# A change to a kernel

A Trainium2 kernel in raw Bass. Each change is traced through the code before it is run; then its result is given, and at the end why.

## The inputs

From the reference program:

~~~python
kernel_name = 'mk_adj_resnorm_d1_adj_r2_7bb461'
_drawn_inputs = setup_inputs
def setup_inputs(seed: int=0):
    np.random.seed(seed)
    _w = jnp.asarray
    def _rec_inputs():
        import jax
        import jax.numpy as jnp
        _gk = jax.random.key(seed)
        x = 7.22e-05 + 1 * jax.random.normal(jax.random.fold_in(_gk, 1), (16, 512, 512), jnp.float32)
        _w = (1.0 + jnp.arange(512, dtype=jnp.float32)) ** (-0.5)
        _w = _w / _w.mean()
        _pij = jnp.clip(0.0078125 * _w[:, None] * _w[None, :], 0.0, 1.0)
        _a = jax.random.uniform(jax.random.fold_in(_gk, 2), (512, 512)) < _pij
        _a = jnp.logical_or(_a, jnp.eye(512, dtype=bool))
        _af = _a.astype(jnp.float32)
        adj = _af
        return (x, adj)
    x, adj = _rec_inputs()
    def _L0_gnn_setup():
        import jax, jax.numpy as jnp
        import numpy as np
        EPS = 1e-08
        def _row_stochastic_causal(A, causal_mask):
            A = A * causal_mask
            deg = jnp.maximum(A.sum(axis=-1, keepdims=True), EPS)
            return A / deg
        key = jax.random.key(seed)
        k = jax.random.split(key, 5)
        B, N, D = (4, 1024, 512)
        s = 1.0 / np.sqrt(D)
        h = jax.random.normal(k[0], (B, N, D), dtype=jnp.float32)
        W_lang = jax.random.normal(k[1], (D, D), dtype=jnp.float32) * s
        W_grav = jax.random.normal(k[2], (D, D), dtype=jnp.float32) * s
        W_V = jax.random.normal(k[3], (D, D), dtype=jnp.float32) * s
        W_O = jax.random.normal(k[4], (D, D), dtype=jnp.float32) * s
        causal_mask = jnp.tril(jnp.ones((N, N), dtype=jnp.float32))
        gate_logit = jnp.zeros((), jnp.float32)
        log_sigma = jnp.zeros((), jnp.float32)
        return {'h': h, 'causal_mask': causal_mask, 'W_lang': W_lang, 'W_grav': W_grav, 'W_V': W_V, 'W_O': W_O, 'gate_logit': gate_logit, 'log_sigma': log_sigma}
    _L0_gnn_all = _L0_gnn_setup()
    _L0_gnn_in = {k: v for k, v in _L0_gnn_all.items() if k in ('W_lang', 'W_grav', 'W_V', 'W_O', 'gate_logit', 'log_sigma')}
    del _L0_gnn_all
    return {'x': x, 'adj': adj, 'L0_gnn_W_lang': _L0_gnn_in['W_lang'], 'L0_gnn_W_grav': _L0_gnn_in['W_grav'], 'L0_gnn_W_V': _L0_gnn_in['W_V'], 'L0_gnn_W_O': _L0_gnn_in['W_O'], 'L0_gnn_gate_logit': _L0_gnn_in['gate_logit'], 'L0_gnn_log_sigma': _L0_gnn_in['log_sigma']}
def setup_inputs(seed=0):
    import zlib
    import numpy as np
    out = dict(_drawn_inputs(seed))
    spreads = {}
    factors = {}
    for name, (base, spread) in spreads.items():
        noise = np.random.default_rng([zlib.crc32(name.encode()), seed]).standard_normal(out[name].shape)
        drawn = base * np.exp(spread * noise) if base else spread * noise
        out[name] = jnp.asarray(drawn.astype(out[name].dtype))
    for name, factor in factors.items():
        out[name] = (out[name] * factor).astype(out[name].dtype)
    return out
~~~

## The kernel

This version passes the check below. Parts that the changes do not touch are left out, as marked.

~~~python
from contextlib import ExitStack
import concourse.bass as bass
from concourse import mybir
ALU = mybir.AluOpType
ACT = mybir.ActivationFunctionType
F32 = mybir.dt.float32
F32R = mybir.dt.float32r
P = 128
EPS_DEG = 1e-8
EPS_NORM = 1e-8
EPS_LN = 1e-5
RING = 4
Q = 32
WARM_UP = 10
G_BLOCKS = [(0, 1, 2), (1, 2, 3), (2, 3), (0, 3)]
OFF_BLOCKS = [(i, j) for i in range(4) for j in G_BLOCKS[i] if j != i]
START = [(kind, k) for k in range(4) for kind in ("xT", "wgT")] + [("wlT", k) for k in range(4)]
PROLOGUE = ([("zg", k) for k in range(4)] + [("zl", k) for k in range(3)] + [("wvo", k) for k in range(4)]
            + [("zl", 3)] + [("u", k) for k in range(4)])
BATCH = ([("zg", 1, 0), ("hsq", 0, 0), ("zg", 1, 1), ("zg", 1, 2), ("zg", 1, 3), ("zl", 1, 0), ("r", 0, 0),
          ("zl", 1, 1), ("zl", 1, 2), ("zl", 1, 3), ("u", 1, 0), ("u", 1, 1), ("u", 1, 2),
          ("u", 1, 3), ("out", 0, 0), ("out", 0, 1), ("out", 0, 2),
          ("out", 0, 3)])
LAST = (BATCH[:10]
        + [("u", 1, 0), ("kT", 0, 0), ("kT", 0, 1), ("out", 0, 0), ("hsq", 1, 0), ("kT", 0, 2), ("kT", 0, 3),
           ("out", 0, 1), ("out", 0, 2), ("r", 1, 0), ("u", 1, 1), ("u", 1, 2), ("u", 1, 3), ("kT", 1, 0),
           ("out", 0, 3), ("kT", 1, 1), ("out", 1, 0), ("kT", 1, 2), ("out", 1, 1), ("kT", 1, 3), ("out", 1, 2),
           ("out", 1, 3)])
SPLIT = ("zg", "zl", "u", "kT")
assert len(BATCH) % 2 == 0
def splits(tiles):
    return [t for t in tiles if t[0] in SPLIT]
class Stream:
    def __init__(self, names, tiles, split, first):
        self.place = {t: n for n, t in enumerate(names)}
        self.place_split = {t: n for n, t in enumerate(splits(names))}
        self.tiles, self.split, self.first = tiles, split, first
    def number(self, name):
        return self.tiles + self.place[name]
    def upto(self, name):
        return self.tiles + (self.place[name] + 1)
    def split_upto(self, name):
        return self.split + (self.place_split[name] + 1)
    def bank(self, name):
        return (self.first + self.place[name]) % RING
def graph_attention(nc, x, adj, w_lang, w_grav, w_v, w_o, gate_logit, log_sigma, out):
    B, N, D = x.shape
    T = N // P
    QN = P // Q
# ... lines 50 to 54 left out
    x_blocks = x.rearrange("b (c j) (k a i) -> b a j k c i", j=Q, k=T, i=Q)
    w_o_blocks = w_o.rearrange("(c j) (k a i) -> a j k c i", j=Q, k=T, i=Q)
    def natural(w):
        return w.rearrange("(t p) d -> p t d", p=P)
    with ExitStack() as ctx:
        def sb(name, shape, dt=F32):
            return ctx.enter_context(nc.sbuf_tensor(name, shape, dt))
        def sem(name):
            return ctx.enter_context(nc.semaphore(name))
        def hi_lo(name):
            return sb(name + "_hi", [P, T, D], F32R), sb(name + "_lo", [P, T, D], F32R)
        wgT, wlT, wvo = hi_lo("wgT"), hi_lo("wlT"), hi_lo("wvo")
        xT, zg, zl, kT = hi_lo("xT"), hi_lo("zg"), hi_lo("zl"), hi_lo("kT")
        u = [hi_lo("u_even"), hi_lo("u_odd")]
        xb = sb("xb", [P, T, N])
        whole = sb("whole", [P, 2, N])
        y = sb("y", [P, T, D])
        ag = sb("ag", [P, T, N])
        al = sb("al", [P, T, N])
        mask = sb("mask", [P, T, N])
        mask_r = sb("mask_r", [P, T, N])
        off = sb("off", [P, len(OFF_BLOCKS), P])
# ... lines 77 to 79 left out
        hsq = sb("hsq", [P, T])
        nsq = sb("nsq", [P, T])
# ... lines 82 to 102 left out
        g_bank = [ctx.enter_context(nc.psum_tensor(f"g_bank{i}", [P, N], F32)) for i in range(T)]
        ring = [ctx.enter_context(nc.psum_tensor(f"ring{i}", [P, N], F32)) for i in range(RING)]
        xb_loaded, y_loaded, stored = sem("xb_loaded"), sem("y_loaded"), sem("stored")
# ... lines 106 to 115 left out
        whole_transposed, whole_hi, whole_split = sem("whole_transposed"), sem("whole_hi"), sem("whole_split")
        stream_ready, hi_written, evacuated = sem("stream_ready"), sem("hi_written"), sem("evacuated")
        gg_rows, gg_diag, gg_off, gg_full = sem("gg_rows"), sem("gg_diag"), sem("gg_off"), sem("gg_full")
        gl_rows, gl_diag, gl_off, gl_full = sem("gl_rows"), sem("gl_diag"), sem("gl_off"), sem("gl_full")
# ... lines 120 to 123 left out
        al_masked, k_ready = sem("al_masked"), sem("k_ready")
        deg_step = sem("deg_step")
        DEG_G, DEG_ALL = 3, 7
        kT_turned, kT_hi_written, kT_split = sem("kT_turned"), sem("kT_hi_written"), sem("kT_split")
        bn_written, moments, var_ready, rstd_ready, y_done = (
            sem("bn_written"), sem("moments"), sem("var_ready"), sem("rstd_ready"), sem("y_done"))
        block = ctx.enter_context(nc.Block())
        def all_batches(engine, batch, last_two):
            per, per_split = len(BATCH), len(splits(BATCH))
            with engine.Fori(0, (B - 2) // 2) as pair:
                for parity in range(2):
                    b = pair * 2 + parity
                    batch(b, parity, Stream(BATCH, b * per + n_pro, b * per_split + n_pro, parity * per % RING))
            b = B - 2
            last_two(b, Stream(LAST, b * per + n_pro, b * per_split + n_pro, 0))
        @block.sync
        def _(sp):
            def load_blocks(tile, blocks, loaded):
                for a in range(QN):
                    sp.dma_start(tile[a * Q:(a + 1) * Q, :, :].rearrange("j k (c i) -> j k c i", i=Q),
                                 blocks[a]).then_inc(loaded, 16)
            def store_rows(b, rows=y):
                for i in range(T):
                    sp.wait_ge(y_done, b * T + (i + 1))
                    sp.dma_start(out_rows[b][i], rows[:, i, :]).then_inc(stored, 16)
            def load_residual(b):
                sp.wait_ge(stored, b * (16 * T))
                sp.dma_start(y[:, :, :], x_rows[b]).then_inc(y_loaded, 16)
            for k in range(T):
                sp.dma_start(y[:, :, k * P:(k + 1) * P], x_rows[0][:, :, k * P:(k + 1) * P])\
                    .then_inc(x0_loaded[k], 16)
            sp.dma_start(wl_nat[:, :, :], natural(w_lang)).then_inc(wl_loaded, 16)
            sp.dma_start(wv_nat[:, :, :], natural(w_v)).then_inc(wv_loaded, 16)
            load_blocks(wo_blocks, w_o_blocks, wo_loaded)
            sp.dma_start(gate_in, gate_logit.to_broadcast([P, 1])).then_inc(scalars_loaded, 16)
            sp.dma_start(sig_in, log_sigma.to_broadcast([P, 1])).then_inc(scalars_loaded, 16)
            sp.dma_start(mask[:, :, :], natural(adj)).then_inc(adj_loaded, 16)
            sp.wait_ge(wv_split, T)
            load_blocks(xb, x_blocks[1], xb_loaded)
            def batch(b, parity, stream):
                sp.wait_ge(whole_transposed, b * T + 2 * T)
                load_blocks(xb, x_blocks[b + 2], xb_loaded)
                store_rows(b)
                load_residual(b + 1)
            def last_two(b, stream):
                sp.wait_ge(whole_transposed, b * T + 2 * T)
                sp.dma_start(y_last[:, :, :], x_rows[b + 1]).then_inc(y_last_loaded, 16)
                store_rows(b)
                store_rows(b + 1, y_last)
            all_batches(sp, batch, last_two)
            sp.wait_ge(stored, 16 * T * B)
        @block.tensor
        def _(pe):
            def claim_bank(n):
                if not isinstance(n, int) or n >= RING:
                    pe.wait_ge(evacuated, n - (RING - 1))
            def transposed(bank, blocks):
                for j, blk in enumerate(blocks):
                    last = nc.tensor.transpose(bank[:, j * P:(j + 1) * P], blk, ident[:, :])
                return last
# ... lines 184 to 188 left out
            def product(psum, left, right):
                for k in range(T):
                    last = product_step(psum, left, right, k)
                return last
            def column_block(pair, i):
                return lambda k: tuple(t[:, k, i * P:(i + 1) * P] for t in pair)
            def whole_row(pair):
                return lambda k: tuple(t[:, k, :] for t in pair)
            def project(bank, kind, i):
                if kind == "zg":
                    last = product(bank[:, :], column_block(wgT, i), whole_row(xT))
                elif kind == "zl":
                    last = product(bank[:, :], column_block(wlT, i), whole_row(xT))
                else:
                    last = product(bank[:, :], column_block(xT, i), whole_row(wvo))
                last.then_inc(stream_ready, 1)
# ... lines 205 to 211 left out
            def mirror(full):
                for s, (i, j) in enumerate(OFF_BLOCKS):
                    last = nc.tensor.transpose(g_bank[j][:, i * P:(i + 1) * P], off[:, s, :], ident[:, :])
                last.then_inc(full, 1)
# ... lines 216 to 262 left out
            class Steps:
                def __init__(self, b, stream):
                    self.b, self.stream = b, stream
                def begin(self, name):
                    claim_bank(self.stream.number(name))
                    return ring[self.stream.bank(name)]
                def gram_g(self, db, row_tiles=range(T)):
                    for i in row_tiles:
                        gram_row(zg, i, gg_rows)
                def gram_l(self, db):
                    for i in range(T):
                        pe.wait_ge(exp_arg, (self.b + db) * T + (i + 1))
                        gram_row(zl, i, gl_rows)
                def mirror_g(self, db):
                    pe.wait_ge(gg_off, (self.b + db) * T + T)
                    mirror(gg_full)
                    pe.wait_ge(hsq_widened, (self.b + db) + 1)
                    self.column_as_rows("hsq", db, hsq_wide)
                def mirror_l(self, db):
                    pe.wait_ge(gl_off, (self.b + db) * T + T)
                    mirror(gl_full)
                def r_as_rows(self, db):
                    pe.wait_ge(r_widened, (self.b + db) + 1)
                    self.column_as_rows("r", db, r_wide)
                def column_as_rows(self, kind, db, wide):
                    bank = self.begin((kind, db, 0))
                    nc.tensor.transpose(bank[:, 0:P], wide[:, :, :].rearrange("p s t -> p (s t)"), ident[:, :])\
                        .then_inc(stream_ready, 1)
                def project(self, kind, i):
                    bank = self.begin((kind, 1, i))
                    if (kind, i) == ("zg", 0):
                        pe.wait_ge(whole_split, self.b * T + 2 * T)
                    project(bank, kind, i)
                def transpose_k(self, db, i):
                    bank = self.begin(("kT", db, i))
                    pe.wait_ge(k_ready, (self.b + db) * T + (i + 1))
                    transposed(bank, [al[:, i, j * P:(j + 1) * P] for j in range(T)]).then_inc(stream_ready, 1)
                def transpose_whole_k(self):
                    for i in range(T):
                        pe.wait_ge(k_ready, self.b * T + (i + 1))
                        transposed(g_bank[i], [al[:, i, j * P:(j + 1) * P] for j in range(T)]).then_inc(kT_turned, 1)
                def aggregate(self, db, i, parity):
                    bank = self.begin(("out", db, i))
                    if ("kT", db, i) in self.stream.place:
                        pe.wait_ge(evacuated, self.stream.upto(("kT", db, i)))
                    else:
                        pe.wait_ge(kT_split, self.b * T + (i + 1))
                    kT_i = [t[:, i, :].rearrange("p (k n) -> p k n", n=P) for t in kT]
                    product(bank[:, :], lambda k: tuple(t[:, k, :] for t in kT_i), whole_row(u[parity]))\
                        .then_inc(stream_ready, 1)
            def batch(b, parity, stream):
                s = Steps(b, stream)
                s.gram_g(0)
                s.project("zg", 0)
                s.mirror_g(0)
                for i in range(1, T):
                    s.project("zg", i)
                s.gram_l(0)
                s.project("zl", 0)
                s.mirror_l(0)
                s.r_as_rows(0)
                for i in range(1, T):
                    s.project("zl", i)
                for i in range(3):
                    s.project("u", i)
                s.transpose_whole_k()
                s.project("u", 3)
                for i in range(T):
                    s.aggregate(0, i, parity)
            def last_two(b, stream):
                s = Steps(b, stream)
                s.gram_g(0)
                s.project("zg", 0)
                s.mirror_g(0)
                for i in range(1, T):
                    s.project("zg", i)
                s.gram_l(0)
                s.project("zl", 0)
                s.mirror_l(0)
                s.r_as_rows(0)
                for i in range(1, T):
                    s.project("zl", i)
                s.project("u", 0)
                pe.wait_ge(evacuated, stream.upto(("zg", 1, T - 1)))
                pe.wait_ge(al_masked, b * T + T)
                s.gram_g(1, range(T - 1))
                s.transpose_k(0, 0)
                s.gram_g(1, [T - 1])
                s.transpose_k(0, 1)
                s.aggregate(0, 0, 0)
                s.mirror_g(1)
                s.transpose_k(0, 2)
                s.transpose_k(0, 3)
                s.aggregate(0, 1, 0)
                s.gram_l(1)
                s.aggregate(0, 2, 0)
                s.r_as_rows(1)
                s.mirror_l(1)
                s.project("u", 1)
                s.project("u", 2)
                s.project("u", 3)
                s.transpose_k(1, 0)
                s.aggregate(0, 3, 0)
                s.transpose_k(1, 1)
                pe.wait_ge(evacuated, stream.upto(("u", 1, T - 1)))
                for i in range(T):
                    s.aggregate(1, i, 1)
                    if i + 2 < T:
                        s.transpose_k(1, i + 2)
            all_batches(pe, batch, last_two)
        @block.scalar
        def _(act):
# ... lines 375 to 379 left out
            def split_hi(bank, ready, pair, i):
                act.wait_ge(stream_ready, ready)
                nc.scalar.activation(pair[0][:, i, :], bank[:, :], ACT.Copy).then_inc(hi_written, 1)
            def whole_hi_part(b, k, pair):
                act.wait_ge(whole_transposed, b * T + (k + 1))
                nc.scalar.activation(pair[0][:, k, :], whole[:, k % 2, :], ACT.Copy).then_inc(whole_hi, 1)
# ... lines 386 to 404 left out
            class Steps:
                def __init__(self, b, stream):
                    self.b, self.stream = b, stream
                def hi(self, kind, db, i, pair):
                    name = (kind, db, i)
                    split_hi(ring[self.stream.bank(name)], self.stream.upto(name), pair, i)
                def hi_k(self, i):
                    act.wait_ge(kT_turned, self.b * T + (i + 1))
                    nc.scalar.activation(kT[0][:, i, :], g_bank[i][:, :], ACT.Copy).then_inc(kT_hi_written, 1)
                def copy_off(self, db, diag_read, done, row_tiles=range(T)):
                    for i in row_tiles:
                        mine = [s for s, (a, _) in enumerate(OFF_BLOCKS) if a == i]
                        j0 = OFF_BLOCKS[mine[0]][1]
                        act.wait_ge(diag_read, (self.b + db) * T + (i + 1))
                        nc.scalar.activation(off[:, mine[0]:mine[-1] + 1, :],
                                             g_bank[i][:, j0 * P:(j0 + len(mine)) * P]
                                             .rearrange("p (c n) -> p c n", n=P), ACT.Copy).then_inc(done, 1)
                def widen(self, db, ready, count, col, wide, done):
                    act.wait_ge(ready, count)
                    nc.scalar.activation(wide[:, :, :], col[:, :].unsqueeze(1).to_broadcast([P, P // T, T]),
                                         ACT.Copy).then_inc(done, 1)
                def widen_hsq(self, db):
                    self.widen(db, gg_diag, (self.b + db) * T + T, hsq, hsq_wide, hsq_widened)
                def widen_r(self, db):
                    self.widen(db, r_ready, (self.b + db) + 1, r, r_wide, r_widened)
                def exp(self, db, i):
                    act.wait_ge(exp_arg, (self.b + db) * T + (i + 1))
                    nc.scalar.activation(ag[:, i, :], ag[:, i, :], ACT.Exp, scale=inv_sigma2).then_inc(exp_done, 1)
                def scale_ag(self, db):
                    act.wait_ge(deg_step, (self.b + db) * DEG_ALL + DEG_G)
                    for i in range(T):
                        nc.scalar.activation(ag[:, i, :], ag[:, i, :], ACT.Copy, scale=scale_g[:, i:i + 1])\
                            .then_inc(ag_scaled, 1)
            def until_zl(s):
                s.copy_off(0, gg_diag, gg_off)
                s.widen_hsq(0)
                s.hi("zg", 1, 0, zg)
                s.exp(0, 0)
                s.hi("zg", 1, 1, zg)
                s.exp(0, 1)
                s.exp(0, 2)
                s.hi("zg", 1, 2, zg)
                s.exp(0, 3)
                s.hi("zg", 1, 3, zg)
                s.copy_off(0, gl_diag, gl_off)
                s.widen_r(0)
                s.hi("zl", 1, 0, zl)
                s.hi("zl", 1, 1, zl)
                s.scale_ag(0)
                s.hi("zl", 1, 2, zl)
                s.hi("zl", 1, 3, zl)
            def batch(b, parity, stream):
                s = Steps(b, stream)
                until_zl(s)
                for i in range(3):
                    s.hi("u", 1, i, u[1 - parity])
                for i in range(T):
                    s.hi_k(i)
                s.hi("u", 1, 3, u[1 - parity])
                for k in range(T):
                    whole_hi_part(b + 2, k, xT)
            def last_two(b, stream):
                s = Steps(b, stream)
                until_zl(s)
                s.hi("u", 1, 0, u[1])
                s.copy_off(1, gg_diag, gg_off, range(T - 1))
                s.hi("kT", 0, 0, kT)
                s.copy_off(1, gg_diag, gg_off, [T - 1])
                s.widen_hsq(1)
                s.hi("kT", 0, 1, kT)
                s.hi("kT", 0, 2, kT)
                s.hi("kT", 0, 3, kT)
                for i in range(T):
                    s.exp(1, i)
                s.copy_off(1, gl_diag, gl_off)
                s.widen_r(1)
                s.scale_ag(1)
                s.hi("u", 1, 1, u[1])
                s.hi("u", 1, 2, u[1])
                s.hi("u", 1, 3, u[1])
                s.hi("kT", 1, 0, kT)
                for i in range(1, T):
                    s.hi("kT", 1, i, kT)
            all_batches(act, batch, last_two)
        @block.vector
        def _(dve):
            def split_lo(bank, hi_count, pair, i):
                dve.wait_ge(hi_written, hi_count)
                nc.vector.tensor_tensor(pair[1][:, i, :], bank[:, :], pair[0][:, i, :].bitcast(F32),
                                        ALU.subtract).then_inc(evacuated, 1)
# ... lines 495 to 500 left out
            def whole_lo_part(b, k, pair):
                dve.wait_ge(whole_hi, b * T + (k + 1))
                nc.vector.tensor_tensor(pair[1][:, k, :], whole[:, k % 2, :], pair[0][:, k, :].bitcast(F32),
                                        ALU.subtract).then_inc(whole_split, 1)
            def x_transpose(b, k):
                if k == 0:
                    dve.wait_ge(xb_loaded, b * (16 * QN))
                whole_transpose(b, k, xb)
# ... lines 509 to 543 left out
            class Steps:
                def __init__(self, b, stream):
                    self.b, self.stream = b, stream
                def rows(self, db, i):
                    return (self.b + db) * T + (i + 1)
                def lo(self, kind, db, i, pair):
                    name = (kind, db, i)
                    split_lo(ring[self.stream.bank(name)], self.stream.split_upto(name), pair, i)
                def lo_k(self, i):
                    dve.wait_ge(kT_hi_written, self.rows(0, i))
                    nc.vector.tensor_tensor(kT[1][:, i, :], g_bank[i][:, :], kT[0][:, i, :].bitcast(F32),
                                            ALU.subtract).then_inc(kT_split, 1)
                def diagonals(self, db, rows_done, factor, col, done, row_tiles=range(T)):
                    for i in row_tiles:
                        dve.wait_ge(rows_done, self.rows(db, i))
                        nc.vector.scalar_tensor_tensor(
                            out=diag_out[:, i, :], in0=g_bank[i][:, i * P:(i + 1) * P], scalar=factor,
                            in1=ident[:, :], op0=ALU.mult, op1=ALU.mult, accum_out=col[:, i:i + 1])\
                            .then_inc(done, 1)
                def repeat_row(self, kind, db):
                    bank = ring[self.stream.bank((kind, db, 0))]
                    dve.wait_ge(stream_ready, self.stream.upto((kind, db, 0)))
                    nc.vector.memset(wait_carrier[:, ("hsq", "r").index(kind)], 0.0)
                    for t in range(T):
                        last = nc.vector.stream_shuffle(row[:, t * P:(t + 1) * P], bank[:, 0:P], [t] * Q)
                    last.then_inc(evacuated, 1)
                def exponent(self, db, i):
                    nc.vector.scalar_tensor_tensor(
                        out=ag[:, i, :], in0=g_bank[i][:, :], scalar=hsq[:, i:i + 1], in1=row[:, :],
                        op0=ALU.subtract, op1=ALU.subtract).then_inc(exp_arg, 1)
                def exponents_row(self, db):
                    self.repeat_row("hsq", db)
                    dve.wait_ge(gg_full, (self.b + db) + 1)
                    dve.wait_ge(evacuated, self.stream.upto(("hsq", db, 0)))
                def mask_ag(self, db, i):
                    dve.wait_ge(exp_done, self.rows(db, i))
                    nc.vector.scalar_tensor_tensor(
                        out=ag[:, i, :], in0=ag[:, i, :], scalar=1.0, in1=mask[:, i, :],
                        op0=ALU.min, op1=ALU.mult, accum_out=sum_g[:, i:i + 1]).then_inc(ag_masked, 1)
                def scale_of_ag(self, db):
                    dve.wait_ge(ag_masked, self.rows(db, T - 1))
                    step = (self.b + db) * DEG_ALL
                    nc.vector.tensor_scalar_max(deg[:, 0, :], sum_g[:, :], EPS_DEG).then_inc(deg_step, 1)
                    dve.wait_ge(deg_step, step + 1)
                    nc.vector.reciprocal(deg[:, 1, :], deg[:, 0, :]).then_inc(deg_step, 1)
                    dve.wait_ge(deg_step, step + 2)
                    nc.vector.tensor_scalar_mul(scale_g[:, :], deg[:, 1, :], w_g).then_inc(deg_step, 1)
                def clamp_norms(self, db):
                    dve.wait_ge(gl_diag, self.rows(db, T - 1))
                    nc.vector.tensor_scalar_max(nsq_max[:, :], nsq[:, :], EPS_NORM * EPS_NORM)\
                        .then_inc(r_clamped, 1)
                def scale_first_mask(self, db):
                    dve.wait_ge(evacuated, self.stream.upto(("r", db, 0)))
                    nc.vector.tensor_tensor(mask_r[:, 0, :], mask[:, 0, :], row[:, :], ALU.mult)\
                        .then_inc(first_mask_r_ready, 1)
                def mask_al(self, db, i):
                    if i == 0:
                        dve.wait_ge(gl_full, (self.b + db) + 1)
                    if db == 0:
                        dve.wait_ge(mask_r_ready, self.rows(0, i))
                    elif i == 0:
                        dve.wait_ge(first_mask_r_ready, 1)
                    else:
                        dve.wait_ge(mask_r_ready, (self.b + db) * T + i)
                    nc.vector.scalar_tensor_tensor(
                        out=al[:, i, :], in0=g_bank[i][:, :], scalar=0.0, in1=mask_r[:, i, :],
                        op0=ALU.max, op1=ALU.mult, accum_out=sum_l[:, i:i + 1]).then_inc(al_masked, 1)
                def scale_of_al(self, db, first=0, end=T, earlier=0):
                    dve.wait_ge(al_masked, self.rows(db, end - 1))
                    step = (self.b + db) * DEG_ALL + (earlier * (DEG_ALL - DEG_G))
                    c = slice(first, end)
                    nc.vector.tensor_tensor(deg[:, 2, c], sum_l[:, c], r[:, c], ALU.mult).then_inc(deg_step, 1)
                    dve.wait_ge(deg_step, step + 4)
                    nc.vector.tensor_scalar_max(deg[:, 3, c], deg[:, 2, c], EPS_DEG).then_inc(deg_step, 1)
                    dve.wait_ge(deg_step, step + 5)
                    nc.vector.reciprocal(deg[:, 4, c], deg[:, 3, c]).then_inc(deg_step, 1)
                    dve.wait_ge(deg_step, step + 6)
                    nc.vector.scalar_tensor_tensor(out=scale_l[:, c], in0=deg[:, 4, c], scalar=w_l, in1=r[:, c],
                                                   op0=ALU.mult, op1=ALU.mult).then_inc(deg_step, 1)
                    dve.wait_ge(deg_step, step + 7)
                def combine(self, db, i):
                    dve.wait_ge(ag_scaled, self.rows(db, i))
                    nc.vector.scalar_tensor_tensor(
                        out=al[:, i, :], in0=al[:, i, :], scalar=scale_l[:, i:i + 1], in1=ag[:, i, :],
                        op0=ALU.mult, op1=ALU.add).then_inc(k_ready, 1)
                def y(self, db):
                    return y_last if db else y
                def residual(self, db, i):
                    name, y_b = ("out", db, i), self.y(db)
                    if i == 0:
                        if db:
                            dve.wait_ge(y_last_loaded, 16)
                        else:
                            dve.wait_ge(y_loaded, self.b * 16)
                    dve.wait_ge(stream_ready, self.stream.upto(name))
                    nc.vector.tensor_tensor(y_b[:, i, :], ring[self.stream.bank(name)][:, :], y_b[:, i, :], ALU.add)\
                        .then_inc(evacuated, 1)
                def row_sums(self, db, i):
                    y_b = self.y(db)
                    dve.wait_ge(evacuated, self.stream.upto(("out", db, i)))
                    nc.vector.bn_stats(bn[:, i, :], y_b[:, i, :]).then_inc(bn_written, 1)
                def statistics(self, db, i):
                    dve.wait_ge(mask_ready, 1)
                    dve.wait_ge(bn_written, self.rows(db, i))
                    nc.vector.bn_aggr(mv[:, i, :], bn[:, i, :]).then_inc(moments, 1)
                    dve.wait_ge(moments, self.rows(db, i))
                    nc.vector.tensor_scalar_add(var_eps[:, i:i + 1], mv[:, i, 1:2], EPS_LN).then_inc(var_ready, 1)
                def normalise(self, db, i):
                    dve.wait_ge(rstd_ready, self.rows(db, i))
                    nc.vector.tensor_scalar(self.y(db)[:, i, :], self.y(db)[:, i, :], mv[:, i, 0:1], rstd[:, i:i + 1],
                                            ALU.subtract, ALU.mult).then_inc(y_done, 1)
            def until_zl(s):
                s.diagonals(0, gg_rows, 0.5, hsq, gg_diag)
                s.lo("zg", 1, 0, zg)
                s.exponents_row(0)
                for i in range(T):
                    s.exponent(0, i)
                s.lo("zg", 1, 1, zg)
                s.mask_ag(0, 0)
                s.mask_ag(0, 1)
                s.lo("zg", 1, 2, zg)
                s.mask_ag(0, 2)
                s.lo("zg", 1, 3, zg)
                s.mask_ag(0, 3)
                s.scale_of_ag(0)
                s.diagonals(0, gl_rows, 1.0, nsq, gl_diag)
                s.clamp_norms(0)
                s.lo("zl", 1, 0, zl)
                s.repeat_row("r", 0)
                s.lo("zl", 1, 1, zl)
                s.lo("zl", 1, 2, zl)
                s.mask_al(0, 0)
                s.mask_al(0, 1)
                s.lo("zl", 1, 3, zl)
                s.mask_al(0, 2)
                s.mask_al(0, 3)
                s.scale_of_al(0)
            def batch(b, parity, stream):
                s = Steps(b, stream)
                u_next = u[1 - parity]
                until_zl(s)
                s.lo("u", 1, 0, u_next)
                s.combine(0, 0)
                s.combine(0, 1)
                s.lo("u", 1, 1, u_next)
                s.combine(0, 2)
                s.combine(0, 3)
                s.lo("u", 1, 2, u_next)
                for i in range(T):
                    s.lo_k(i)
                s.lo("u", 1, 3, u_next)
                x_transpose(b + 2, 0)
                for i in range(T):
                    if i + 1 < T:
                        x_transpose(b + 2, i + 1)
                    whole_lo_part(b + 2, i, xT)
                    s.residual(0, i)
                    s.row_sums(0, i)
                    s.statistics(0, i)
                    if i:
                        s.normalise(0, i - 1)
                s.normalise(0, T - 1)
            def last_two(b, stream):
                s = Steps(b, stream)
                until_zl(s)
                s.lo("u", 1, 0, u[1])
                for i in range(T):
                    s.combine(0, i)
                s.diagonals(1, gg_rows, 0.5, hsq, gg_diag, range(T - 1))
# ... lines 713 to 788 left out
            def inverse_norms(b):
                pool.wait_ge(r_clamped, b + 1)
                nc.gpsimd.tensor_tensor(r[:, :], nsq_max[:, :], neg_half[:, :], ALU.pow).then_inc(r_ready, 1)
# ... lines 792 to 801 left out
            def batch(b, parity, stream):
                inverse_norms(b)
                scale_mask(stream, 0)
                inverse_deviations(b)
            def last_two(b, stream):
                inverse_norms(b)
                scale_mask(stream, 0)
                inverse_deviations(b, range(2))
                inverse_norms(b + 1)
                scale_mask(stream, 1, first=1)
                inverse_deviations(b, [2, 3])
                inverse_deviations(b + 1)
            all_batches(pool, batch, last_two)
_INS = ["x", "adj", "L0_gnn_W_lang", "L0_gnn_W_grav", "L0_gnn_W_V", "L0_gnn_W_O", "L0_gnn_gate_logit",
        "L0_gnn_log_sigma"]
def kernel(**inputs):
# ... lines 818 to 823 left out
    for name in _INS:
# ... lines 825 to 828 left out
        args.append(nc.dram_tensor(f"in_{name}_dram", a.shape, _mybir.dt.from_np(a.dtype), kind="ExternalInput").ap())
    shape = arrays["in_x_dram"].shape
    args.append(nc.dram_tensor("out_0_dram", shape, _mybir.dt.float32, kind="ExternalOutput").ap())
# ... lines 832 to 835 left out
~~~

## The check

Each version is built for the chip and then run in the instruction-level simulator with its race detector on. The run must end, and the outputs must be finite and agree with the reference within bounds. A version can fail by a data race, a semaphore race, a deadlock, NaN or inf, wrong values, a read of memory that it has not written, or a refusal by the build. The simulator fills memory that was never written with NaN and refuses most reads of bytes that still belong to an earlier tile.

## Change 1, to the kernel above

~~~diff
--- before.py
+++ after.py
@@ -18,16 +18,14 @@
 PROLOGUE = ([("zg", k) for k in range(4)] + [("zl", k) for k in range(3)] + [("wvo", k) for k in range(4)]
             + [("zl", 3)] + [("u", k) for k in range(4)])
 BATCH = ([("zg", 1, 0), ("hsq", 0, 0), ("zg", 1, 1), ("zg", 1, 2), ("zg", 1, 3), ("zl", 1, 0), ("r", 0, 0),
-          ("zl", 1, 1), ("zl", 1, 2), ("zl", 1, 3), ("u", 1, 0), ("u", 1, 1), ("u", 1, 2),
-          ("u", 1, 3), ("out", 0, 0), ("out", 0, 1), ("out", 0, 2),
-          ("out", 0, 3)])
+          ("zl", 1, 1), ("zl", 1, 2), ("zl", 1, 3), ("u", 1, 0), ("u", 1, 1), ("u", 1, 2), ("u", 1, 3)]
+         + [("out", 0, i) for i in range(4)])
 LAST = (BATCH[:10]
         + [("u", 1, 0), ("kT", 0, 0), ("kT", 0, 1), ("out", 0, 0), ("hsq", 1, 0), ("kT", 0, 2), ("kT", 0, 3),
            ("out", 0, 1), ("out", 0, 2), ("r", 1, 0), ("u", 1, 1), ("u", 1, 2), ("u", 1, 3), ("kT", 1, 0),
            ("out", 0, 3), ("kT", 1, 1), ("out", 1, 0), ("kT", 1, 2), ("out", 1, 1), ("kT", 1, 3), ("out", 1, 2),
            ("out", 1, 3)])
 SPLIT = ("zg", "zl", "u", "kT")
-assert len(BATCH) % 2 == 0
 def splits(tiles):
     return [t for t in tiles if t[0] in SPLIT]
 class Stream:
@@ -124,9 +122,20 @@
         al_masked, k_ready = sem("al_masked"), sem("k_ready")
         deg_step = sem("deg_step")
         DEG_G, DEG_ALL = 3, 7
-        kT_turned, kT_hi_written, kT_split = sem("kT_turned"), sem("kT_hi_written"), sem("kT_split")
         bn_written, moments, var_ready, rstd_ready, y_done = (
             sem("bn_written"), sem("moments"), sem("var_ready"), sem("rstd_ready"), sem("y_done"))
+        k_blocks = sem("k_blocks")
+        kT_hi_written = sem("kT_hi_written")
+        kT_split = sem("kT_split")
+        off_stored = sem("off_stored")
+        off_loaded = sem("off_loaded")
+        k_turned = nc.dram_tensor("k_turned", [T, P, N], F32).ap()
+        k_by_part = k_turned.rearrange("t (b j) (d r) -> t d j b r", j=Q, d=QN)
+        k_stored = [sem(f"k_stored{i}") for i in range(T)]
+        k_loaded = [sem(f"k_loaded{i}") for i in range(T)]
+        off_turned = nc.dram_tensor("off_turned", [2, P, len(OFF_BLOCKS) * P], F32).ap()
+        off_by_part = off_turned.rearrange("g (b j) (d r) -> g d j b r", j=Q, d=QN)
+        off_wide = off[:, :, :].rearrange("p s n -> p (s n)")
         block = ctx.enter_context(nc.Block())
         def all_batches(engine, batch, last_two):
             per, per_split = len(BATCH), len(splits(BATCH))
@@ -160,17 +169,51 @@
             sp.dma_start(mask[:, :, :], natural(adj)).then_inc(adj_loaded, 16)
             sp.wait_ge(wv_split, T)
             load_blocks(xb, x_blocks[1], xb_loaded)
-            def batch(b, parity, stream):
-                sp.wait_ge(whole_transposed, b * T + 2 * T)
-                load_blocks(xb, x_blocks[b + 2], xb_loaded)
+            def turn_off(which, b, rows_done):
+                g = ("g", "l").index(which)
+                sp.wait_ge(rows_done, b * T + T)
+                sp.dma_start(off_turned[g], off_wide).then_inc(off_stored, 16)
+                sp.wait_ge(off_stored, b * 32 + (g + 1) * 16)
+                for d in range(QN):
+                    sp.dma_start(off_wide[d * Q:(d + 1) * Q, :].rearrange("j (b r) -> j b r", b=QN),
+                                 off_by_part[g, d]).then_inc(off_loaded, 16)
+            def turn_k(b):
+                for i in range(T):
+                    sp.wait_ge(k_blocks, b * T + (i + 1))
+                    sp.dma_start(k_turned[i], ag[:, i, :]).then_inc(k_stored[i], 16)
+                    if i:
+                        fetch_k(b, i - 1)
+                fetch_k(b, T - 1)
+            def fetch_k(b, i):
+                sp.wait_ge(k_stored[i], b * 16 + 16)
+                for d in range(QN):
+                    sp.dma_start(al[d * Q:(d + 1) * Q, i, :].rearrange("j (b r) -> j b r", b=QN),
+                                 k_by_part[i, d]).then_inc(k_loaded[i], 16)
+            def load_x(b):
+                sp.wait_ge(whole_transposed, b * T)
+                load_blocks(xb, x_blocks[b], xb_loaded)
+            def turns(b, residual=True):
+                turn_off("g", b, gg_off)
+                if residual:
+                    load_residual(b)
+                turn_off("l", b, gl_off)
+                turn_k(b)
+            def batch(b):
+                load_x(b + 3)
                 store_rows(b)
-                load_residual(b + 1)
+                turns(b + 1)
             def last_two(b, stream):
                 sp.wait_ge(whole_transposed, b * T + 2 * T)
                 sp.dma_start(y_last[:, :, :], x_rows[b + 1]).then_inc(y_last_loaded, 16)
                 store_rows(b)
                 store_rows(b + 1, y_last)
-            all_batches(sp, batch, last_two)
+            load_x(2)
+            turns(0, residual=False)
+            with sp.Fori(0, B - 3) as step:
+                batch(step)
+            store_rows(B - 3)
+            load_residual(B - 2)
+            last_two(B - 2, None)
             sp.wait_ge(stored, 16 * T * B)
         @block.tensor
         def _(pe):
@@ -276,6 +319,8 @@
                 def mirror_g(self, db):
                     pe.wait_ge(gg_off, (self.b + db) * T + T)
                     mirror(gg_full)
+                    self.hsq_as_rows(db)
+                def hsq_as_rows(self, db):
                     pe.wait_ge(hsq_widened, (self.b + db) + 1)
                     self.column_as_rows("hsq", db, hsq_wide)
                 def mirror_l(self, db):
@@ -297,16 +342,12 @@
                     bank = self.begin(("kT", db, i))
                     pe.wait_ge(k_ready, (self.b + db) * T + (i + 1))
                     transposed(bank, [al[:, i, j * P:(j + 1) * P] for j in range(T)]).then_inc(stream_ready, 1)
-                def transpose_whole_k(self):
-                    for i in range(T):
-                        pe.wait_ge(k_ready, self.b * T + (i + 1))
-                        transposed(g_bank[i], [al[:, i, j * P:(j + 1) * P] for j in range(T)]).then_inc(kT_turned, 1)
-                def aggregate(self, db, i, parity):
+                def aggregate(self, db, i, parity, by_dma=False):
                     bank = self.begin(("out", db, i))
-                    if ("kT", db, i) in self.stream.place:
+                    if by_dma:
+                        pe.wait_ge(kT_split, self.b * T + (i + 1))
+                    else:
                         pe.wait_ge(evacuated, self.stream.upto(("kT", db, i)))
-                    else:
-                        pe.wait_ge(kT_split, self.b * T + (i + 1))
                     kT_i = [t[:, i, :].rearrange("p (k n) -> p k n", n=P) for t in kT]
                     product(bank[:, :], lambda k: tuple(t[:, k, :] for t in kT_i), whole_row(u[parity]))\
                         .then_inc(stream_ready, 1)
@@ -314,21 +355,18 @@
                 s = Steps(b, stream)
                 s.gram_g(0)
                 s.project("zg", 0)
-                s.mirror_g(0)
+                s.hsq_as_rows(0)
                 for i in range(1, T):
                     s.project("zg", i)
                 s.gram_l(0)
                 s.project("zl", 0)
-                s.mirror_l(0)
                 s.r_as_rows(0)
                 for i in range(1, T):
                     s.project("zl", i)
-                for i in range(3):
+                for i in range(T):
                     s.project("u", i)
-                s.transpose_whole_k()
-                s.project("u", 3)
-                for i in range(T):
-                    s.aggregate(0, i, parity)
+                for i in range(T):
+                    s.aggregate(0, i, parity, by_dma=True)
             def last_two(b, stream):
                 s = Steps(b, stream)
                 s.gram_g(0)
@@ -409,8 +447,10 @@
                     name = (kind, db, i)
                     split_hi(ring[self.stream.bank(name)], self.stream.upto(name), pair, i)
                 def hi_k(self, i):
-                    act.wait_ge(kT_turned, self.b * T + (i + 1))
-                    nc.scalar.activation(kT[0][:, i, :], g_bank[i][:, :], ACT.Copy).then_inc(kT_hi_written, 1)
+                    act.wait_ge(k_loaded[i], self.b * (16 * QN) + 16 * QN)
+                    nc.scalar.activation(kT[0][:, i, :].rearrange("p (k b i) -> p k b i", k=T, i=Q),
+                                         al[:, i, :].rearrange("p (b k i) -> p k b i", k=T, i=Q), ACT.Copy)\
+                        .then_inc(kT_hi_written, 1)
                 def copy_off(self, db, diag_read, done, row_tiles=range(T)):
                     for i in row_tiles:
                         mine = [s for s, (a, _) in enumerate(OFF_BLOCKS) if a == i]
@@ -419,6 +459,16 @@
                         nc.scalar.activation(off[:, mine[0]:mine[-1] + 1, :],
                                              g_bank[i][:, j0 * P:(j0 + len(mine)) * P]
                                              .rearrange("p (c n) -> p c n", n=P), ACT.Copy).then_inc(done, 1)
+                def copy_mirrors(self, which, done):
+                    act.wait_ge(off_loaded, self.b * (32 * QN) + (16 * QN) * (("g", "l").index(which) + 1))
+                    mirrored = off_wide.rearrange("p (b s i) -> p s b i", b=QN, i=Q)
+                    for j in (1, 2, 3, 0):
+                        mine = [s for s, (_, c) in enumerate(OFF_BLOCKS) if c == j]
+                        i0 = OFF_BLOCKS[mine[0]][0]
+                        last = nc.scalar.activation(
+                            g_bank[j][:, i0 * P:(i0 + len(mine)) * P].rearrange("p (s b i) -> p s b i", b=QN, i=Q),
+                            mirrored[:, mine[0]:mine[-1] + 1, :, :], ACT.Copy)
+                    last.then_inc(done, 1)
                 def widen(self, db, ready, count, col, wide, done):
                     act.wait_ge(ready, count)
                     nc.scalar.activation(wide[:, :, :], col[:, :].unsqueeze(1).to_broadcast([P, P // T, T]),
@@ -435,34 +485,44 @@
                     for i in range(T):
                         nc.scalar.activation(ag[:, i, :], ag[:, i, :], ACT.Copy, scale=scale_g[:, i:i + 1])\
                             .then_inc(ag_scaled, 1)
-            def until_zl(s):
-                s.copy_off(0, gg_diag, gg_off)
+            def until_zl(s, by_dma=False):
+                if not by_dma:
+                    s.copy_off(0, gg_diag, gg_off)
                 s.widen_hsq(0)
                 s.hi("zg", 1, 0, zg)
+                if by_dma:
+                    s.copy_mirrors("g", gg_full)
+                    s.hi("zg", 1, 1, zg)
                 s.exp(0, 0)
-                s.hi("zg", 1, 1, zg)
+                if not by_dma:
+                    s.hi("zg", 1, 1, zg)
                 s.exp(0, 1)
                 s.exp(0, 2)
                 s.hi("zg", 1, 2, zg)
                 s.exp(0, 3)
                 s.hi("zg", 1, 3, zg)
-                s.copy_off(0, gl_diag, gl_off)
+                if not by_dma:
+                    s.copy_off(0, gl_diag, gl_off)
                 s.widen_r(0)
                 s.hi("zl", 1, 0, zl)
+                if by_dma:
+                    s.copy_mirrors("l", gl_full)
                 s.hi("zl", 1, 1, zl)
                 s.scale_ag(0)
                 s.hi("zl", 1, 2, zl)
                 s.hi("zl", 1, 3, zl)
             def batch(b, parity, stream):
                 s = Steps(b, stream)
-                until_zl(s)
+                until_zl(s, by_dma=True)
                 for i in range(3):
                     s.hi("u", 1, i, u[1 - parity])
-                for i in range(T):
-                    s.hi_k(i)
+                s.hi_k(0)
                 s.hi("u", 1, 3, u[1 - parity])
+                s.hi_k(1)
                 for k in range(T):
                     whole_hi_part(b + 2, k, xT)
+                    if k + 2 < T:
+                        s.hi_k(k + 2)
             def last_two(b, stream):
                 s = Steps(b, stream)
                 until_zl(s)
@@ -549,17 +609,19 @@
                 def lo(self, kind, db, i, pair):
                     name = (kind, db, i)
                     split_lo(ring[self.stream.bank(name)], self.stream.split_upto(name), pair, i)
-                def lo_k(self, i):
-                    dve.wait_ge(kT_hi_written, self.rows(0, i))
-                    nc.vector.tensor_tensor(kT[1][:, i, :], g_bank[i][:, :], kT[0][:, i, :].bitcast(F32),
-                                            ALU.subtract).then_inc(kT_split, 1)
-                def diagonals(self, db, rows_done, factor, col, done, row_tiles=range(T)):
+                def diagonals(self, db, rows_done, factor, col, done, row_tiles=range(T), turned=None):
                     for i in row_tiles:
                         dve.wait_ge(rows_done, self.rows(db, i))
                         nc.vector.scalar_tensor_tensor(
                             out=diag_out[:, i, :], in0=g_bank[i][:, i * P:(i + 1) * P], scalar=factor,
                             in1=ident[:, :], op0=ALU.mult, op1=ALU.mult, accum_out=col[:, i:i + 1])\
                             .then_inc(done, 1)
+                        if turned is not None:
+                            mine = [s for s, (a, _) in enumerate(OFF_BLOCKS) if a == i]
+                            j0 = OFF_BLOCKS[mine[0]][1]
+                            nc.vector.transpose(
+                                off_wide.rearrange("p (d s i) -> p s d i", d=QN, i=Q)[:, mine[0]:mine[-1] + 1],
+                                g_bank[i][:, j0 * P:(j0 + len(mine)) * P]).then_inc(turned, 1)
                 def repeat_row(self, kind, db):
                     bank = ring[self.stream.bank((kind, db, 0))]
                     dve.wait_ge(stream_ready, self.stream.upto((kind, db, 0)))
@@ -573,6 +635,8 @@
                         op0=ALU.subtract, op1=ALU.subtract).then_inc(exp_arg, 1)
                 def exponents_row(self, db):
                     self.repeat_row("hsq", db)
+                    self.exponents_full(db)
+                def exponents_full(self, db):
                     dve.wait_ge(gg_full, (self.b + db) + 1)
                     dve.wait_ge(evacuated, self.stream.upto(("hsq", db, 0)))
                 def mask_ag(self, db, i):
@@ -626,6 +690,16 @@
                     nc.vector.scalar_tensor_tensor(
                         out=al[:, i, :], in0=al[:, i, :], scalar=scale_l[:, i:i + 1], in1=ag[:, i, :],
                         op0=ALU.mult, op1=ALU.add).then_inc(k_ready, 1)
+                def turn_k(self, i):
+                    dve.wait_ge(k_ready, self.rows(0, i))
+                    nc.vector.transpose(ag[:, i, :].rearrange("p (d k i) -> p k d i", d=QN, i=Q), al[:, i, :])\
+                        .then_inc(k_blocks, 1)
+                def lo_k(self, i):
+                    dve.wait_ge(kT_hi_written, self.rows(0, i))
+                    nc.vector.tensor_tensor(kT[1][:, i, :].rearrange("p (k b i) -> p k b i", k=T, i=Q),
+                                            al[:, i, :].rearrange("p (b k i) -> p k b i", k=T, i=Q),
+                                            kT[0][:, i, :].bitcast(F32).rearrange("p (k b i) -> p k b i", k=T, i=Q),
+                                            ALU.subtract).then_inc(kT_split, 1)
                 def y(self, db):
                     return y_last if db else y
                 def residual(self, db, i):
@@ -652,13 +726,14 @@
                     dve.wait_ge(rstd_ready, self.rows(db, i))
                     nc.vector.tensor_scalar(self.y(db)[:, i, :], self.y(db)[:, i, :], mv[:, i, 0:1], rstd[:, i:i + 1],
                                             ALU.subtract, ALU.mult).then_inc(y_done, 1)
-            def until_zl(s):
-                s.diagonals(0, gg_rows, 0.5, hsq, gg_diag)
+            def until_zl(s, by_dma=False):
+                s.diagonals(0, gg_rows, 0.5, hsq, gg_diag, turned=gg_off if by_dma else None)
                 s.lo("zg", 1, 0, zg)
-                s.exponents_row(0)
+                s.repeat_row("hsq", 0)
+                s.lo("zg", 1, 1, zg)
+                s.exponents_full(0)
                 for i in range(T):
                     s.exponent(0, i)
-                s.lo("zg", 1, 1, zg)
                 s.mask_ag(0, 0)
                 s.mask_ag(0, 1)
                 s.lo("zg", 1, 2, zg)
@@ -666,39 +741,45 @@
                 s.lo("zg", 1, 3, zg)
                 s.mask_ag(0, 3)
                 s.scale_of_ag(0)
-                s.diagonals(0, gl_rows, 1.0, nsq, gl_diag)
+                s.diagonals(0, gl_rows, 1.0, nsq, gl_diag, turned=gl_off if by_dma else None)
                 s.clamp_norms(0)
                 s.lo("zl", 1, 0, zl)
                 s.repeat_row("r", 0)
                 s.lo("zl", 1, 1, zl)
-                s.lo("zl", 1, 2, zl)
                 s.mask_al(0, 0)
                 s.mask_al(0, 1)
-                s.lo("zl", 1, 3, zl)
+                s.lo("zl", 1, 2, zl)
                 s.mask_al(0, 2)
                 s.mask_al(0, 3)
                 s.scale_of_al(0)
             def batch(b, parity, stream):
                 s = Steps(b, stream)
                 u_next = u[1 - parity]
-                until_zl(s)
+                until_zl(s, by_dma=True)
+                s.combine(0, 0)
+                s.lo("zl", 1, 3, zl)
+                s.turn_k(0)
+                s.combine(0, 1)
                 s.lo("u", 1, 0, u_next)
-                s.combine(0, 0)
-                s.combine(0, 1)
-                s.lo("u", 1, 1, u_next)
+                s.turn_k(1)
                 s.combine(0, 2)
                 s.combine(0, 3)
+                s.turn_k(2)
+                s.turn_k(3)
+                s.lo("u", 1, 1, u_next)
                 s.lo("u", 1, 2, u_next)
-                for i in range(T):
-                    s.lo_k(i)
+                s.lo_k(0)
+                x_transpose(b + 2, 0)
                 s.lo("u", 1, 3, u_next)
-                x_transpose(b + 2, 0)
+                s.lo_k(1)
                 for i in range(T):
                     if i + 1 < T:
                         x_transpose(b + 2, i + 1)
                     whole_lo_part(b + 2, i, xT)
                     s.residual(0, i)
                     s.row_sums(0, i)
+                    if i + 2 < T:
+                        s.lo_k(i + 2)
                     s.statistics(0, i)
                     if i:
                         s.normalise(0, i - 1)
@@ -706,6 +787,7 @@
             def last_two(b, stream):
                 s = Steps(b, stream)
                 until_zl(s)
+                s.lo("zl", 1, 3, zl)
                 s.lo("u", 1, 0, u[1])
                 for i in range(T):
                     s.combine(0, i)
~~~

### Trace

1. The diff, in order.
- `BATCH` is spelled differently with the same 18 entries; the assert goes.
- Semaphores: `kT_turned` goes; `k_blocks`, `off_stored`, `off_loaded`, `k_stored[4]`, `k_loaded[4]` come. DRAM scratch `k_turned` and `off_turned`; view `off_wide` [128, 768].
- sync: `turn_off`, `turn_k`, `fetch_k`, `load_x`, its own loop over B-3 steps.
- tensor: batches drop `mirror_g`, `mirror_l`, `transpose_whole_k`; `aggregate` gets `by_dma`.
- scalar: `hi_k` reads `al`; `copy_mirrors` writes `g_bank`; `until_zl` takes `by_dma`.
- vector: `diagonals` may transpose into `off`; `turn_k`, new `lo_k`; `until_zl` reordered; batch reordered; `last_two` gains a `lo("zl", 1, 3)`.

2. Stream numbers. The list is zg0=0, hsq=1, zg1=2, zg2=3, zg3=4, zl0=5, r=6, zl1=7, zl2=8, zl3=9, u0..u3=10..13, out=14..17, as before. 18 is even, so the dropped assert still held.

3. Mirror layout. `OFF_BLOCKS` is (0,1),(0,2),(1,2),(1,3),(2,3),(3,0). The 32x32 transpose leaves in `off_wide[32a+r, d*192+s*32+i]` the value G[32a+i, s, 32d+r]. The store and `off_by_part[g, d]` move row 32b+j, column d*192+r to partition 32d+j, column b*192+r. The result at partition 32d+j, column (b,s,i) is G[32b+i, s, 32d+j], the mirror. `copy_mirrors` reads it as `p s b i`. For j=1 it takes s0 into block 0; for j=2 s1,s2 into blocks 0,1; for j=3 s3,s4 into 1,2; for j=0 s5 into block 3. These are the blocks `G_BLOCKS` leaves out. Values fit. Partitions are reached through dim 0 on the SBUF side of each DMA, as the Trainium skill's DMA page demands; K's path has the same form with r=128.

4. Is `off` ever overwritten early? Within a batch the "l" transposes follow `exponents_full`, which waits on `gg_full`, raised after `copy_mirrors("g")`. The next batch's follow `mask_al`, which waits on `gl_full`. The loads over `off_wide` wait on `off_stored` b*32+(g+1)*16: 16, 32 at b=0; 416+16 at b=13. `off_loaded` reaches 64 then 128 per batch, matching `32 * QN` = 128.

5. `g_bank` conflicts. `copy_mirrors` writes after all four `gg_off` increments, which follow the DVE's reads. `gram_l` waits on `exp_arg`, after the exponents. With `transpose_whole_k` gone, the next `gram_g` follows `aggregate`, whose `kT_split` wait is fed by `lo_k`, later on the DVE than `mask_al`. `gram_row` is partly left out, but this order is printed.

6. K through DRAM. `turn_k(i)` writes `ag[:, i]` after `combine` and its `k_ready` wait. `fetch_k` overwrites `al[:, i]` after `k_stored[i]`, which follows `k_blocks`. The next batch's `exponent` rewrites `ag` on the DVE after `lo_k`, which depends on `kT_hi_written`, `k_loaded[i]` and so `k_stored[i]`. `kT` is rewritten by `hi_k` only after the next batch's `hi("zg"...)` saw PE finish the earlier aggregates. That chain holds.

7. Does a steady batch deadlock? ACT with `by_dma=True`: hi zg0, `copy_mirrors("g")`, hi zg1, exp 0. DVE: lo zg0, repeat hsq, lo zg1, `exponents_full`, exponents. hi zg1 comes before exp 0, so lo zg1 is met. Later, hi_k(0), hi u3, hi_k(1), whole_hi 0, hi_k(2), whole_hi 1, hi_k(3) meets DVE lo_k(0), x_transpose 0, lo u3, lo_k(1), x_transpose 1, whole_lo 0, residual 0, lo_k(2), x_transpose 2, whole_lo 1, residual 1, lo_k(3). Out 2 needs lo_k(2), issued in trip 0; out 3 needs lo_k(3), issued in trip 1. Every wait is met.

8. Sync counts, B=16: `load_x(2)`, `turns(0)`, steps 0..12 load x 3..15 and turn 1..13, then `store_rows(13)`, `load_residual(14)`, `last_two(14)`. `load_x(15)` waits for 60 transposes, made by batch 12. `store_rows` and the residual loads keep their counts. All closed.

9. Now `last_two` with `by_dma=False`, b=14. Does the DVE's reordering of `until_zl` have its partner on ACT? DVE order is unconditional: `s.lo("zg", 1, 0, zg)`, `s.repeat_row("hsq", 0)`, `s.lo("zg", 1, 1, zg)`, `s.exponents_full(0)`, then `exponent`. ACT order is: `copy_off`, `widen_hsq`, `hi("zg", 1, 0)`, `s.exp(0, 0)`, and only then, under `if not by_dma:`, `s.hi("zg", 1, 1, zg)`.

10. With numbers. `split_lo` for zg1 waits `hi_written` >= split+2. ACT has raised it to split+1 with zg0. ACT's next instruction, `exp(0, 0)`, does `act.wait_ge(exp_arg, 57)`. `exp_arg` stands at 56 after fourteen batches; its next increment is in `exponent(0, 0)`, which the DVE issues after the blocked lo zg1. The Trainium skill's PSUM page calls the ScalarE and VectorE queues strict FIFO, so neither passes its own wait. No other printed line raises `hi_written` or `exp_arg` at this point. The old DVE order, exponents before lo zg1, matched this ACT order; the change moved it for both modes and ACT for one only.

11. The rest of `last_two`: `lo("zl", 1, 3)` is restored before u0, so evacuation order would hold; its lines beyond that are partly left out. New operands: DVE reads one PSUM tensor into SBUF, ACT writes F32 to PSUM; GpSimd touches neither. Semaphores grow by about ten, against the 256 on the core, of which some are reserved.

12. Forecast: batches 0 to 13 run cleanly on the printed lines; then ACT at `exp(0, 0)` and DVE at lo zg1 of batch 14 wait on each other on every schedule. No earlier race or refusal was found, so a deadlock is expected to be met first.

Verdict before the run: it deadlocks (chance of passing: 3 in 100).

### Result

The version deadlocked.

~~~text
DeadlockException: Deadlock detected!
simulate(): machine quiescent with 65 timeline(s) still parked — deadlock:
  core 0 I-1437: parked on SemWait { wait: SyncWait { sync_type: semaphore, id: 149, ant_name: Some("exp_arg"), wait_mode: sem_ge_imm, wait_value: Some(57), wait_reg: None }, receive_overhead_ns: 29 }
  core 0 I-1455: parked on DeviceA
~~~

## Trying a fix

Step 10 found this fault: I-1437, parked on `exp_arg` >= 57, is its ACT `exp(0, 0)` of batch 14. The message is cut at I-1455. A repair must issue `hi("zg", 1, 1)` before that exponential in both modes, matching the DVE order the change chose.

~~~diff
--- before.py
+++ after.py
@@ -493,8 +493,6 @@
                 if by_dma:
                     s.copy_mirrors("g", gg_full)
-                    s.hi("zg", 1, 1, zg)
+                s.hi("zg", 1, 1, zg)
                 s.exp(0, 0)
-                if not by_dma:
-                    s.hi("zg", 1, 1, zg)
                 s.exp(0, 1)
                 s.exp(0, 2)
~~~

In batch 14 ACT now raises `hi_written` for zg1 after only `copy_off`, `widen_hsq` and zg0, all of which PE and DVE can serve, so lo zg1 frees the exponents. The steady order and every count stay the same. The zl part also matches, with zl3 evacuated before u0. The remaining risk is a fault hidden in the left-out tail of `last_two` or in a count reached only after batch 14 starts. Chance of passing: 87 in 100.

The patched version passed the check.

The run confirms that this order ends the deadlock and that the rest of `last_two` holds in the simulator; the patched version was not run on a chip. It cures the fault by removing the cycle, with all other parts of the change kept. Two statements are too strong. "I-1437 [...] is its ACT `exp(0, 0)`" is not shown, since the tensor engine's `gram_l(0)` waits for 57 too. "A repair must issue" is false: the old DVE order for `last_two` would also do.

## Why change 1 failed

The deciding rule is the code's waits plus the Trainium skill's PSUM page, by which the ScalarE and VectorE queues are strict FIFO: an increment queued behind a blocked wait cannot arrive. By it a chip would hang too.

Before the change the vector engine ran the exponents ahead of `lo("zg", 1, 1)`, so ACT's order, exponential first, was harmless in every batch.

The trace in hindsight. The forecast was right. Steps 9 and 10 decided it: the mode-independent vector order against the mode-dependent scalar order. Steps 5 and 11 touched left-out lines (`gram_row`, the rest of `last_two`) and said so; the verdict did not rest on them. In both printed lines that can wait for 57, that value belongs to b = 14, so the failing run had reached that batch. The patched version, which differs only in this order, settles for the simulator the layouts and counts of steps 3 to 8.

To carry over. When a helper shared by two modes is reordered on one engine, run the partner engine's order by hand in each mode, the default argument and the peeled last iterations included, and check that no wait's increment is queued behind a wait on the other engine that itself needs an increment queued behind the first wait. An increment behind a wait that can still be met is harmless.
